# A change to a kernel

A Trainium2 kernel in Tile for eight cores. Each change is traced through the code before it is run; then its result is given, and at the end why.

## The inputs

From the reference program:

~~~python
kernel_name = 'mk_prb_d1_jaxref_r4_faa65b'
~~~

The reference program's inputs, by name, type and shape, before any split over the cores:

~~~text
L0_attn_x: bfloat16 [16, 512, 256]
L0_attn_Wq: bfloat16 [512, 256]
L0_attn_Wkv_down: bfloat16 [64, 256]
L0_attn_Wk_up: bfloat16 [512, 64]
L0_attn_Wv_up: bfloat16 [512, 64]
L0_attn_Wo: bfloat16 [256, 512]
L0_ffn_w_gate: bfloat16 [704, 256]
L0_ffn_w_up: bfloat16 [704, 256]
L0_ffn_w_down: bfloat16 [256, 704]
~~~

## The kernel

This version passes the check below.

~~~python
import concourse.bass as bass
from concourse import mybir
from concourse.kernels.custom_comms.mesh import tile_mesh_allgather_device
from concourse.libnrt import PhysicalAddress, get_dma_mask_from_physical, logical_to_physical_core_id
F32 = mybir.dt.float32
F16 = mybir.dt.float16
BF = mybir.dt.bfloat16
I32 = mybir.dt.int32
U16 = mybir.dt.uint16
A = mybir.AluOpType
AF = mybir.ActivationFunctionType
X = mybir.AxisListType.X
ALL = ("core_a", "core_b", "hbm")
GROUPS = [list(range(8))]
NT = 8
NH = 16
P1 = 4
ET = mybir.EngineType
MANUAL = {ET.PE, ET.DVE, ET.Activation, ET.Pool, ET.SP}
MAGIC = 1.5 * 2.0**22
NORM_ON_ACT = range(0, NH, 2)
def input_shard_spec():
    return {
        "L0_attn_x": (ALL, None, None),
        "L0_ffn_w_gate": (("core_a", "core_b"), "hbm"),
        "L0_ffn_w_up": (("core_a", "core_b"), "hbm"),
        "L0_ffn_w_down": (ALL, None),
    }
def gather_on_rank0(tc, cc, recv, out, mine):
    for arm in tc.SwitchCoreId([mybir.EngineType.Pool]):
        me = arm.logical % 8
        phys = [logical_to_physical_core_id(arm.logical - me + r, arm.node_id_4, trn_type="TRN2") for r in range(8)]
        masks = [get_dma_mask_from_physical(p, phys[0]) for p in phys]
        to = PhysicalAddress.from_phys(phys[0])
        cc.remote_dma(out[:, me], mine, remote_sem=recv, pid=to.pnc, routing_id=to.rid, dma_engine_mask=masks[me])
        if me == 0:
            cc.wait_inc(recv, sum(m.bit_count() for m in masks), acquire=[out])
def v16(ap):
    return ap.rearrange("p (b j) -> p b j", j=16)
def ajb(ap):
    return ap.rearrange("p (a j b) -> p a j b", a=4, j=16)
def bc(ap):
    return ap.rearrange("p (a b) -> p a b", a=4)[:, :, None, :].to_broadcast([128, 4, 16, 11])
def fp4_exponent(nc, y, e):
    nc.vector.tensor_scalar(e.bitcast(I32), y.bitcast(I32), 0x7F800000, None, A.bitwise_and)
    nc.vector.tensor_scalar(e, e, 1.0, MAGIC, A.max, A.mult)
def fp4_grid(nc, y, e, y3, out, scale_bc):
    nc.gpsimd.tensor_tensor(y, y, e, A.add)
    nc.gpsimd.tensor_tensor(y, y, e, A.subtract)
    nc.gpsimd.tensor_tensor(out, y3, scale_bc, A.mult)
def kernel(tc, ins, outs):
    nc = tc.nc
    out = outs[0]
    x = ins["L0_attn_x"]
    with (
        tc.sbuf_pool(name="const", bufs=1) as cp,
        tc.sbuf_pool(name="work", bufs=2) as wp,
        tc.sbuf_pool(name="pexp", bufs=3) as ep,
        tc.psum_pool(name="psA", bufs=2) as pA,
        tc.psum_pool(name="psB", bufs=3) as pB,
        tc.psum_pool(name="psC", bufs=3) as pC,
        tc.manual_schedule(engines=MANUAL),
    ):
        due, clock = [], [0]
        def later(n, f, *a):
            due.append((clock[0] + n, f, a))
        def tick():
            now = [d for d in due if d[0] <= clock[0]]
            due[:] = [d for d in due if d[0] > clock[0]]
            for _, f, a in now:
                f(*a)
            clock[0] += 1
        xb = cp.tile([128, NT, 256], BF, name="xb")
        xf = x[:, :, :].rearrange("b (t p) d -> p (b t) d", p=128)
        nc.sync.dma_start(out=xb[:, 0:2, :], in_=xf[:, 0:2, :])
        nc.scalar.dma_start(out=xb[:, 2:4, :], in_=xf[:, 2:4, :])
        wkv = cp.tile([64, 256], BF, name="wkv")
        nc.scalar.dma_start(out=wkv[:], in_=ins["L0_attn_Wkv_down"][:, :])
        wk = cp.tile([128, 4, 64], BF, name="wk")
        nc.scalar.dma_start(out=wk[:], in_=ins["L0_attn_Wk_up"][:, :].rearrange("(k p) m -> p k m", p=128))
        wq = cp.tile([128, 4, 256], BF, name="wq")
        nc.scalar.dma_start(out=wq[:], in_=ins["L0_attn_Wq"][:, :].rearrange("(k p) m -> p k m", p=128))
        for i in range(2, 4):
            nc.sync.dma_start(out=xb[:, 2 * i : 2 * i + 2, :], in_=xf[:, 2 * i : 2 * i + 2, :])
        wgu = cp.tile([88, 4, 128], BF, name="wgu")
        nc.sync.dma_start(out=wgu[:, 0:2, :], in_=ins["L0_ffn_w_gate"][:, :].rearrange("(h p) c -> p h c", p=88))
        nc.sync.dma_start(out=wgu[:, 2:4, :], in_=ins["L0_ffn_w_up"][:, :].rearrange("(h p) c -> p h c", p=88))
        wd = cp.tile([32, 704], BF, name="wd")
        nc.sync.dma_start(out=wd[:], in_=ins["L0_ffn_w_down"][:, :])
        wv = cp.tile([128, 4, 64], BF, name="wv")
        nc.sync.dma_start(out=wv[:], in_=ins["L0_attn_Wv_up"][:, :].rearrange("(k p) m -> p k m", p=128))
        wo = cp.tile([128, 2, 512], BF, name="wo")
        nc.sync.dma_start(out=wo[:], in_=ins["L0_attn_Wo"][:, :].rearrange("(k p) m -> p k m", p=128))
        warm = cp.tile([128, 512], BF, name="warm")
        nc.vector.memset(warm[:], 0.0)
        mhalf = cp.tile([128, 4], F32, name="mhalf")
        nc.vector.memset(mhalf[:], -0.5)
        idf = cp.tile([128, 128], F32, name="idf")
        nc.gpsimd.memset(idf[:], 0.0)
        nc.gpsimd.affine_select(
            out=idf[:], in_=idf[:], compare_op=A.not_equal, fill=1.0, base=0,
            pattern=[[-1, 128]], channel_multiplier=1,
        )
        idh = cp.tile([128, 128], F16, name="idh")
        idb = cp.tile([128, 128], BF, name="idb")
        dummy = cp.tile([128, 4], F32, name="dummy")
        nc.scalar.activation(dummy[:], mhalf[:], AF.Exp)
        LT = [cp.tile([128, 1024], F16, name=f"LT{i}") for i in range(2)]
        QA = [cp.tile([128, 8, 512], F16, name=f"QA{i}") for i in range(2)]
        LR = [slice(0, 64), slice(64, 128)]
        ZR = [slice(64, 128), slice(0, 64)]
        OR = [slice(64, 65), slice(0, 1)]
        for i in range(2):
            eng = (nc.vector, nc.gpsimd)[i]
            eng.memset(LT[i][ZR[i], :], 0.0)
            eng.memset(LT[i][OR[i], :], -1.0)
            for g in (0, 4):
                eng.memset(QA[i][ZR[i], g : g + 4, :], 0.0)
        Ln = cp.tile([128, NT, 65], F16, name="Ln")
        nc.gpsimd.memset(Ln[:, :, 64:65], 1.0)
        def warm_up(n):
            for _ in range(n):
                pwm = pB.tile([128, 512], F32, name="pwm", tag="B")
                nc.tensor.matmul(pwm[:], warm[:, 0:128], warm[:], start=True, stop=True)
        st = cp.tile([128, NT, 6], F32, name="st")
        mv = cp.tile([128, NT, 2], F32, name="mv")
        rstd = cp.tile([128, NT], F32, name="rstd")
        nmean = cp.tile([128, NT], F32, name="nmean")
        xn = cp.tile([128, NT, 256], F16, name="xn")
        xn32 = cp.tile([128, NT, 256], F32, name="xn32")
        xnT = cp.tile([128, 2, 1024], F16, name="xnT")
        def ln_stats(t):
            nc.vector.bn_stats(st[:, t, :], xb[:, t, :])
            nc.vector.bn_aggr(mv[:, t, :], st[:, t, :])
        def ln_rstd(hb):
            sl = slice(4 * hb, 4 * hb + 4)
            nc.vector.tensor_scalar(rstd[:, sl], mv[:, sl, 1], 1e-5, None, A.add)
            nc.gpsimd.tensor_tensor(rstd[:, sl], rstd[:, sl], mhalf[:], A.pow)
        def ln_xn(t):
            nc.vector.tensor_scalar(xn[:, t, :], xb[:, t, :], mv[:, t, 0:1], rstd[:, t : t + 1], A.subtract, A.mult)
        def ln_nmean(hb):
            sl = slice(4 * hb, 4 * hb + 4)
            nc.vector.scalar_tensor_tensor(nmean[:, sl], mv[:, sl, 0], -1.0, rstd[:, sl], A.mult, A.mult)
        def xn_transpose(hb):
            ts = range(4 * hb, 4 * hb + 4)
            for k in range(2):
                pt = pC.tile([128, 4, 128], F16, name="pt", tag="C")
                for t in ts:
                    nc.tensor.transpose(pt[:, t - 4 * hb, :], xn[:, t, k * 128 : k * 128 + 128], idh[:])
                nc.scalar.copy(xnT[:, k, hb * 512 : hb * 512 + 512], pt[:].rearrange("p a b -> p (a b)"))
        wkvT = cp.tile([128, 2, 128], F16, name="wkvT")
        Mw = cp.tile([128, 2, 4, 128], F16, name="Mw")
        def weights_qk():
            pw = pC.tile([128, 2, 64], BF, name="pw", tag="C")
            for k in range(2):
                nc.tensor.transpose(pw[:, k, :], wkv[:, k * 128 : k * 128 + 128], idb[0:64, 0:64])
            nc.scalar.copy(wkvT[:, :, 0:64], pw[:])
            nc.scalar.copy(wkvT[:, :, 64:128], pw[:])
            for par in range(2):
                pm = pA.tile([128, 2, 4, 64], F32, name="pm", tag="A")
                for mt in range(2):
                    for pr in range(4):
                        nc.tensor.matmul(
                            pm[:, mt, pr, :],
                            wq[64 * par : 64 * par + 64, pr, mt * 128 : mt * 128 + 128],
                            wk[64 * par : 64 * par + 64, pr, :],
                            start=True, stop=True,
                        )
                nc.scalar.mul(Mw[:, :, :, 64 * par : 64 * par + 64], pm[:], 0.125)
        def latents(b):
            tk = slice(b * 512, b * 512 + 512)
            pl = pA.tile([128, 512], F32, name="pl", tag="A")
            for k in range(2):
                nc.tensor.matmul(pl[:], wkvT[:, k, :], xnT[:, k, tk], start=(k == 0), stop=(k == 1))
            nc.vector.tensor_copy(LT[0][0:64, tk], pl[0:64, :])
            nc.scalar.copy(LT[1][64:128, tk], pl[64:128, :])
        def latents_n(b):
            pn = pA.tile([128, 4, 64], F32, name="pn", tag="A")
            for t in range(4):
                for k in range(2):
                    nc.tensor.matmul(
                        pn[:, t, :], xnT[:, k, (4 * b + t) * 128 : (4 * b + t + 1) * 128], wkvT[:, k, 0:64],
                        start=(k == 0), stop=(k == 1),
                    )
            nc.scalar.copy(Ln[:, 4 * b : 4 * b + 4, 0:64], pn[:])
        def queries(g):
            b, pr = divmod(g, 4)
            pq = pC.tile([128, 512], F32, name="pq", tag="C")
            for k in range(2):
                nc.tensor.matmul(
                    pq[:], Mw[:, k, pr, :], xnT[:, k, b * 512 : b * 512 + 512], start=(k == 0), stop=(k == 1)
                )
            nc.scalar.copy(QA[0][0:64, g, :], pq[0:64, :])
            nc.scalar.copy(QA[1][64:128, g, :], pq[64:128, :])
        wguq = cp.tile([88, 4, 128], F16, name="wguq")
        wdq = cp.tile([32, 704], F16, name="wdq")
        wsend = cp.tile([128, 544], F16, name="wsend")
        wall = cp.tile([128, 8, 544], F16, name="wall")
        nc.gpsimd.memset(wsend[64:128, 512:544], 0.0)
        wspec = {
            "gu": (88, 32, wgu[:].rearrange("p a b -> p (a b)")),
            "d": (32, 44, wd[:]),
        }
        wst = {}
        for tag, (P, NB, _) in wspec.items():
            F = NB * 16
            wst[tag] = [
                cp.tile([P, n], F32, name=f"w{i}_{tag}") for i, n in enumerate((NB, NB, F, F))
            ]
        def wq_scale(tag):
            P, NB, w = wspec[tag]
            am = wst[tag][0]
            nc.vector.tensor_reduce(am[:], v16(w), X, A.max, apply_absolute_value=True)
        def wq_inv(tag):
            am, iv, _, _ = wst[tag]
            nc.vector.tensor_scalar(am[:], am[:], 1.0 / 6.0, 1e-12, A.mult, A.max)
            nc.vector.reciprocal(iv[:], am[:])
        def wq_ratio(tag):
            P, NB, w = wspec[tag]
            am, iv, y, _ = wst[tag]
            nc.vector.tensor_scalar(iv[:], iv[:], 1.0 - 2.0**-22, None, A.mult)
            nc.gpsimd.tensor_tensor(v16(y[:]), v16(w), iv[:, :, None].to_broadcast([P, NB, 16]), A.mult)
        def wq_grid(tag):
            am, _, y, e = wst[tag]
            fp4_exponent(nc, y[:], e[:])
            if tag == "gu":
                fp4_grid(
                    nc, y[:], e[:], v16(y[:]), v16(wguq[:].rearrange("p a b -> p (a b)")),
                    am[:, :, None].to_broadcast([88, 32, 16]),
                )
            else:
                fp4_grid(
                    nc, y[:], e[:], y[:].rearrange("p (a b j) -> p a b j", a=4, j=16),
                    wdq[:].rearrange("p (a j b) -> p a b j", a=4, j=16),
                    am[:].rearrange("p (a b) -> p a b", a=4)[:, :, :, None].to_broadcast([32, 4, 11, 16]),
                )
        def send_gu():
            pg = pC.tile([128, 4, 88], F16, name="pg", tag="C")
            for i in range(4):
                nc.tensor.transpose(pg[:, i, :], wguq[:, i, :], idh[0:88, 0:88])
            nc.vector.tensor_copy(
                wsend[:, 0:352].rearrange("p (m j b) -> p m j b", m=2, j=16),
                pg[:].rearrange("p a b -> p (a b)").rearrange("p (m b j) -> p m j b", m=2, j=16),
            )
        def send_d():
            pd = pC.tile([128, 6, 32], F16, name="pd", tag="C")
            for c in range(6):
                n = 128 if c < 5 else 64
                nc.tensor.transpose(pd[0:n, c, :], wdq[:, c * 128 : c * 128 + n], idh[0:32, 0:32])
            ds = wsend[:, 352:544].rearrange("p (c o) -> p c o", c=6)
            nc.vector.tensor_copy(ds[:, 0:5, :], pd[:, 0:5, :])
            nc.vector.tensor_copy(ds[0:64, 5, :], pd[0:64, 5, :])
            later(1, send_all)
        def send_all():
            tile_mesh_allgather_device(tc, wall[:], wsend[:], "R p f -> S p R f", replica_groups=GROUPS)
        wak = wall[:].rearrange("p (a k) n -> p a k n", k=2)
        def w_up(m, k, hf):
            return wak[:, 2 * hf : 2 * hf + 2, k, 176 * m : 176 * m + 176]
        def w_down(c):
            return wall[:, :, 352 + 32 * c : 384 + 32 * c]
        woT = cp.tile([128, 4, 256], BF, name="woT")
        BT = cp.tile([128, 4, 256], F16, name="BT")
        def weights_vo(step):
            if step == 0:
                pwo = pC.tile([128, 4, 256], BF, name="pwo", tag="C")
                for dt_ in range(4):
                    for ot in range(2):
                        nc.tensor.transpose(
                            pwo[:, dt_, ot * 128 : ot * 128 + 128], wo[:, ot, dt_ * 128 : dt_ * 128 + 128], idb[:]
                        )
                nc.scalar.copy(woT[:], pwo[:])
                return
            half = step - 1
            pb = pC.tile([128, 2, 256], F32, name="pb", tag="C")
            for par in range(2):
                ps = slice(64 * par, 64 * par + 64)
                for i in range(2):
                    pr = 2 * half + i
                    nc.tensor.matmul(pb[ps, i, :], wv[ps, pr, :], woT[ps, pr, :], start=True, stop=True)
            nc.scalar.copy(BT[:, 2 * half : 2 * half + 2, :], pb[:])
        xq = cp.tile([128, NT, 256], F16, name="xq")
        xqT = cp.tile([128, 2, 1024], F16, name="xqT")
        def normal_x(t2):
            for t in (t2, t2 + 1):
                nc.scalar.activation(
                    xn32[:, t, :], xb[:, t, :], AF.Identity, bias=nmean[:, t : t + 1], scale=rstd[:, t : t + 1]
                )
        fl = "p t (b j) -> p (t b) j"
        def quant_x(t2):
            d3 = xn32[:, t2 : t2 + 2, :].rearrange(fl, j=16)
            am = wp.tile([128, 32], F32, name="am_x")
            nc.vector.tensor_reduce(am[:], d3, X, A.max, apply_absolute_value=True)
            later(1, quant_x1, t2, d3, am)
        def quant_x1(t2, d3, am):
            nc.vector.tensor_scalar(am[:], am[:], 1.0 / 6.0, 1e-12, A.mult, A.max)
            later(1, quant_x2, t2, d3, am)
        def quant_x2(t2, d3, am):
            iv = wp.tile([128, 32], F32, name="iv_x")
            nc.vector.reciprocal(iv[:], am[:])
            y = wp.tile([128, 512], F32, name="y_x")
            nc.gpsimd.tensor_tensor(v16(y[:]), d3, iv[:, :, None].to_broadcast([128, 32, 16]), A.mult)
            later(3, quant_x3, t2, am, y)
        def quant_x3(t2, am, y):
            e = wp.tile([128, 512], F32, name="e_x")
            fp4_exponent(nc, y[:], e[:])
            fp4_grid(
                nc, y[:], e[:], v16(y[:]), xq[:, t2 : t2 + 2, :].rearrange(fl, j=16),
                am[:, :, None].to_broadcast([128, 32, 16]),
            )
            later(6, xq_transpose, t2)
        def xq_transpose(t2):
            px = pC.tile([128, 2, 2, 128], F16, name="px", tag="C")
            for i in range(2):
                for k in range(2):
                    nc.tensor.transpose(px[:, k, i, :], xq[:, t2 + i, k * 128 : k * 128 + 128], idh[:])
            nc.scalar.copy(xqT[:, :, t2 * 128 : t2 * 128 + 256], px[:].rearrange("p k t c -> p k (t c)"))
        On = cp.tile([128, NT, 512], F16, name="On")
        OT = cp.tile([128, 4, 1024], F16, name="OT")
        mcs, PTs, pos_ = {}, {}, {}
        def head(h):
            g, par = divmod(h, 2)
            return g, par, g // 4, g % 4
        def s_max(h, qt):
            g, par, b, pr = head(h)
            if par == 0 and qt == 0:
                mcs[g] = wp.tile([128, 2, 4], F16, name="mc", bufs=3)
            ps = pB.tile([128, 512], F32, name="ps", tag="B")
            nc.tensor.matmul(
                ps[:], QA[par][:, g, qt:512:4], LT[par][:, b * 512 : b * 512 + 512], start=True, stop=True
            )
            return g, par, qt, ps
        def s_max_reduce(g, par, qt, ps):
            nc.vector.tensor_reduce(mcs[g][:, par, qt : qt + 1], ps[:], X, A.max)
            if qt == 3:
                nc.sync.dma_start(out=QA[par][OR[par], g, :], in_=mcs[g][:, par, :])
        def scores(h, kt):
            g, par, b, pr = head(h)
            if kt == 0:
                PTs[h] = ep.tile([128, 4, 512], F16, name="PT")
            sT = pA.tile([128, 512], F32, name="sT", tag="A")
            ks = slice((4 * b + kt) * 128, (4 * b + kt) * 128 + 128)
            nc.tensor.matmul(sT[:], LT[par][:, ks], QA[par][:, g, :], start=True, stop=True)
            nc.scalar.activation(PTs[h][:, kt, :], sT[:], AF.Exp)
        def av(h, qt):
            g, par, b, pr = head(h)
            if qt == 0:
                pos_[h] = pC.tile([128, 4, 65], F32, name="po", tag="C")
            for kt in range(4):
                nc.tensor.matmul(
                    pos_[h][:, qt, :], PTs[h][:, kt, qt * 128 : qt * 128 + 128], Ln[:, 4 * b + kt, :],
                    start=(kt == 0), stop=(kt == 3),
                )
            if qt == 3:
                rl = wp.tile([128, 4], F32, name="rl")
                nc.vector.reciprocal(rl[:], pos_[h][:, :, 64])
                later(1, norm, h, rl)
        def norm(h, rl):
            g, par, b, pr = head(h)
            po = pos_[h]
            hh = 2 * pr + par
            if h in NORM_ON_ACT:
                for q in range(4):
                    nc.scalar.mul(On[:, 4 * b + q, hh * 64 : hh * 64 + 64], po[:, q, 0:64], rl[:, q : q + 1])
            else:
                nc.vector.tensor_tensor(
                    On[:, 4 * b : 4 * b + 4, hh * 64 : hh * 64 + 64], po[:, :, 0:64],
                    rl[:, :, None].to_broadcast([128, 4, 64]), A.mult,
                )
            if h % 2 == 1:
                later(2, o_transpose, h // 2)
        def o_transpose(g):
            b, pr = divmod(g, 4)
            pot = pC.tile([128, 4, 128], F16, name="pot", tag="C")
            for qt in range(4):
                nc.tensor.transpose(pot[:, qt, :], On[:, 4 * b + qt, pr * 128 : pr * 128 + 128], idh[:])
            nc.scalar.copy(OT[:, pr, b * 512 : b * 512 + 512], pot[:].rearrange("p a b -> p (a b)"))
        def scores2(s, i):
            qh, h = s // 8, 8 + s % 8
            g, par, b, pr = head(h)
            if i == 0:
                PTs[NH + s] = ep.tile([128, 4, 256], F16, name="PT2")
            pool, tag = (pA, "A") if s < 6 or i == 0 else (pB, "B")
            sT = pool.tile([128, 2, 256], F32, name="sT2", tag=tag)
            for k in range(2):
                ks = slice((4 + 2 * i + k) * 128, (4 + 2 * i + k) * 128 + 128)
                nc.tensor.matmul(
                    sT[:, k, :], LT[par][:, ks], QA[par][:, g, 256 * qh : 256 * qh + 256], start=True, stop=True
                )
            nc.scalar.activation(PTs[NH + s][:, 2 * i : 2 * i + 2, :], sT[:], AF.Exp)
        def av2(s, i):
            qh, hh_ = s // 8, s % 8
            if i == 0:
                pos_[NH + s] = pC.tile([128, 2, 65], F32, name="po2", tag="C")
            po = pos_[NH + s]
            for kt in range(4):
                nc.tensor.matmul(
                    po[:, i, :], PTs[NH + s][:, kt, i * 128 : i * 128 + 128], Ln[:, 4 + kt, :],
                    start=(kt == 0), stop=(kt == 3),
                )
            if i == 1:
                rl = wp.tile([128, 2], F32, name="rl2")
                nc.vector.reciprocal(rl[:], po[:, :, 64])
                later(1, norm2, s, rl)
        def norm2(s, rl):
            qh, hh_ = s // 8, s % 8
            po = pos_[NH + s]
            t0 = 4 + 2 * qh
            if s % 2 == 0:
                for q in range(2):
                    nc.scalar.mul(On[:, t0 + q, hh_ * 64 : hh_ * 64 + 64], po[:, q, 0:64], rl[:, q : q + 1])
            else:
                nc.vector.tensor_tensor(
                    On[:, t0 : t0 + 2, hh_ * 64 : hh_ * 64 + 64], po[:, :, 0:64],
                    rl[:, :, None].to_broadcast([128, 2, 64]), A.mult,
                )
                later(2, o_transpose2, s % 8 // 2, qh)
        def o_transpose2(pr, qh):
            t0 = 4 + 2 * qh
            pot = pC.tile([128, 2, 128], F16, name="pot2", tag="C")
            for q in range(2):
                nc.tensor.transpose(pot[:, q, :], On[:, t0 + q, pr * 128 : pr * 128 + 128], idh[:])
            nc.scalar.copy(OT[:, pr, t0 * 128 : t0 * 128 + 256], pot[:].rearrange("p a b -> p (a b)"))
        hh = cp.tile([128, NT, 704], F16, name="hh")
        mine = cp.tile([128, NT, 256], BF, name="mine")
        acc = cp.tile([128, 2, 256], F32, name="acc")
        hqT_s = {}
        hq_s = [cp.tile([128, 768], BF, name=f"hq{i}") for i in range(3)]
        for i in range(3):
            nc.gpsimd.memset(hq_s[i][:, 704:768], 0.0)
        def ffn_up(t, hf):
            pgu = []
            for m, pool, tag in ((0, pA, "A"), (1, pC, "C")):
                p2 = pool.tile([128, 2, 176], F32, name="p2" + tag, tag=tag)
                for k in range(2):
                    nc.tensor.matmul(
                        p2[:], xqT[:, k, t * 128 : t * 128 + 128], w_up(m, k, hf), start=(k == 0), stop=(k == 1)
                    )
                pgu.append(p2)
            sg = wp.tile([128, 2, 176], F32, name="sg", bufs=3)
            nc.scalar.activation(sg[:], pgu[0][:], AF.Silu)
            later(1, ffn_h, t, hf, sg, pgu)
        def ffn_h(t, hf, sg, pgu):
            nc.vector.scalar_tensor_tensor(
                hh[:, t, 352 * hf : 352 * hf + 352].rearrange("p (a n) -> p a n", a=2),
                sg[:], 2.0**-7, pgu[1][:], A.mult, A.mult,
            )
        def ffn_quant(t):
            hm = wp.tile([128, 44], F32, name="hm", bufs=3)
            nc.vector.tensor_reduce(
                hm[:], hh[:, t, :].rearrange("p (a j b) -> p a b j", a=4, j=16), X, A.max, apply_absolute_value=True
            )
            later(1, ffn_quant1, t, hm)
        def ffn_quant1(t, hm):
            nc.vector.tensor_scalar(hm[:], hm[:], 2.0**21 / 6.0, 1e-12 * 2.0**14, A.mult, A.max)
            hi = wp.tile([128, 44], F32, name="hi", bufs=3)
            nc.vector.reciprocal(hi[:], hm[:])
            later(1, ffn_quant2, t, hm, hi)
        def ffn_quant2(t, hm, hi):
            hi16 = wp.tile([128, 44], F16, name="hi16", bufs=3)
            nc.vector.tensor_scalar(hi16[:], hi[:], 128.0, 60000.0, A.mult, A.min)
            yh = wp.tile([128, 704], F16, name="yh", bufs=3)
            nc.vector.tensor_tensor(ajb(yh[:]), ajb(hh[:, t, :]), bc(hi16[:]), A.mult)
            later(1, ffn_quant3, t, hm, yh)
        def ffn_quant3(t, hm, yh):
            yu = yh[:].bitcast(U16)
            nc.vector.tensor_scalar(yu, yu, 255, None, A.add)
            nc.vector.tensor_scalar(yu, yu, 0xFE00, None, A.bitwise_and)
            nc.gpsimd.tensor_tensor(ajb(hq_s[t % 3][:, 0:704]), ajb(yh[:]), bc(hm[:]), A.mult)
        def hq_transpose(t):
            pht = pC.tile([128, 6, 128], BF, name="pht", tag="C")
            for c in range(6):
                nc.tensor.transpose(pht[:, c, :], hq_s[t % 3][:, c * 128 : c * 128 + 128], idb[:])
            hqT = wp.tile([128, 6, 128], BF, name="hqT", bufs=4)
            if t < 5:
                nc.scalar.copy(hqT[:], pht[:])
            else:
                nc.vector.tensor_copy(hqT[:], pht[:])
            hqT_s[t] = hqT
        def ffn_down(t, prs):
            hqT = hqT_s.pop(t)
            pf = pC.tile([128, 256], F32, name="pf", tag="C")
            nc.tensor.matmul(pf[:], idb[:], xb[:, t, :], start=True, stop=False)
            for pr in prs:
                nc.tensor.matmul(pf[:], OT[:, pr, t * 128 : t * 128 + 128], BT[:, pr, :], start=False, stop=False)
            pf3 = pf[:].rearrange("p (r o) -> p r o", r=8)
            for c in range(6):
                nc.tensor.matmul(pf3, hqT[:, c, :], w_down(c), start=False, stop=(c == 5))
            if len(prs) == 4:
                nc.scalar.copy(mine[:, t, :], pf[:])
            else:
                nc.scalar.copy(acc[:, t - 6, :], pf[:])
        def attn_out(t, prs):
            pf = pC.tile([128, 256], F32, name="pf2", tag="C")
            for pr in prs:
                nc.tensor.matmul(
                    pf[:], OT[:, pr, t * 128 : t * 128 + 128], BT[:, pr, :], start=(pr == prs[0]), stop=(pr == prs[-1])
                )
            nc.vector.tensor_tensor(mine[:, t, :], pf[:], acc[:, t - 6, :], A.add)
        of = out[:, :, :].rearrange("(r b) (t p) d -> p r b t d", r=8, p=128)
        CH = ((0, 2), (2, 2), (4, 2), (6, 1), (7, 1))
        evs = {t0: cp.tile([128, 8, n, 256], BF, name=f"every{t0}") for t0, n in CH}
        def clear_out():
            for e in evs.values():
                nc.gpsimd.memset(e[:].bitcast(F32), 0.0)
        def send_out(i):
            t0, n = CH[i]
            gather_on_rank0(tc, cc, cc.sems[i], evs[t0][:], mine[:, t0 : t0 + n, :])
            if t0 < 6:
                later(6, store_out, i)
            else:
                store_out(i)
        def store_out(i):
            t0, n = CH[i]
            for t in range(n):
                nc.sync.dma_start(out=of[:, :, t0 // 4, t0 % 4 + t, :], in_=evs[t0][:, :, t, :])
        maxes = [(h, qt) for h in range(NH) for qt in range(4)]
        pend = []
        def next_max(n=1):
            for _ in range(n):
                if maxes:
                    pend.append(s_max(*maxes.pop(0)))
        def reduce_max(n=2):
            for _ in range(n):
                if pend:
                    s_max_reduce(*pend.pop(0))
        warm_up(12)
        nc.vector.tensor_copy(idb[:], idf[:])
        nc.vector.tensor_copy(idh[:], idf[:])
        weights_qk()
        warm_up(4)
        for t in range(4):
            ln_stats(t)
        ln_rstd(0)
        wq_scale("gu")
        for t in range(4):
            ln_xn(t)
        xn_transpose(0)
        wq_inv("gu")
        wq_scale("d")
        wq_ratio("gu")
        wq_inv("d")
        wq_ratio("d")
        latents(0)
        queries(0)
        next_max(3)
        ln_nmean(0)
        reduce_max(1)
        queries(1)
        next_max(1)
        latents_n(0)
        reduce_max(1)
        next_max(1)
        normal_x(0)
        reduce_max(1)
        next_max(1)
        reduce_max(1)
        next_max(1)
        later(0, wq_grid, "gu")
        later(1, wq_grid, "d")
        later(0, queries, 2)
        later(4, queries, 3)
        for t in range(4, 8):
            later(t - 3, ln_stats, t)
        later(5, ln_rstd, 1)
        later(8, ln_nmean, 1)
        for t in range(4, 8):
            later(6 + (t - 4) // 2, ln_xn, t)
        later(9, xn_transpose, 1)
        later(11, latents, 1)
        later(12, latents_n, 1)
        later(14, queries, 4)
        later(8, send_gu)
        later(11, send_d)
        for n in range(4):
            if n:
                later((0, 3, 9, 12)[n], normal_x, 2 * n)
            later((2, 5, 10, 13)[n], quant_x, 2 * n)
        for h in range(P1):
            for i in range(4):
                scores(h, i)
                reduce_max()
                if i == 3:
                    for qt in range(4):
                        later(2 + qt, av, h, qt)
                tick()
                next_max()
        later(4, clear_out)
        for t in range(NT):
            for hf in range(2):
                ffn_up(t, hf)
                reduce_max()
                tick()
                if (2 * t + hf) % 4 != 3:
                    next_max()
        for n in range(1, 4):
            later((1, 4, 8, 12)[n], queries, 4 + n)
        for n in range(3):
            later((16, 18, 20)[n], weights_vo, n)
        with tc.collective(replica_groups=GROUPS, shared_outs=[e[:] for e in evs.values()], sems=len(CH)) as cc:
            for t in range(NT):
                q = (1, 6, 11, 16, 20, 24, 28, 32)[t]
                later(q, ffn_quant, t)
                later(q + 7, hq_transpose, t)
                d = (25, 27, 29, 31, 38, 39, 42, 46)[t]
                later(d, ffn_down, t, range((4, 4, 4, 4, 4, 4, 1, 2)[t]))
                if t in (1, 3, 5):
                    later(d + 1, send_out, t // 2)
            for h in range(P1, 8):
                for i in range(4):
                    scores(h, i)
                    reduce_max()
                    if i == 3:
                        for qt in range(4):
                            later(2 + qt, av, h, qt)
                    tick()
                    next_max()
            for s in range(16):
                for i in range(2):
                    scores2(s, i)
                    reduce_max()
                    if i == 1:
                        for q in range(2):
                            later(2 + q, av2, s, q)
                    tick()
                    next_max()
            while due:
                tick()
            for t in (6, 7):
                attn_out(t, range(1 if t == 6 else 2, 4))
                send_out(t - 3)
~~~

## The check

Each version is built for the chip and then run in the instruction-level simulator with its race detector on. The run must end, and the outputs must be finite and agree with the reference within bounds. A version can fail by a data race, a semaphore race, a deadlock, NaN or inf, wrong values, a read of memory that it has not written, or a refusal by the build. The simulator fills memory that was never written with NaN and refuses most reads of bytes that still belong to an earlier tile. Tile gives a tile its slot at its first write; tiles of one tag take their slots in the order in which the code first writes them, while other ready work may be reordered; a deadlock over slots is found when the kernel is built. The race detector takes semaphore waits and drains, with what follows from them, as order. Queue order serves between TensorE's matmuls and transposes, except in the row-tile case below; on another engine it does not order a compute instruction's write after an earlier compute instruction's read, whatever the distance. It also counts as data races, when nothing orders them, two engines on one PSUM bank and 32-partition quadrant, reads included; two matmuls from different row tiles of one tiling mode into one bank and quadrant; and two Pool instructions in which different Q7 cores both read or both write the same 16 partitions, the cores being counted from each operand's start partition. A wait on an engine's compute instruction covers its earlier compute instructions. Most reads of SBUF or PSUM bytes last written under another tensor's name are refused, padding included.

## Change 1, to the kernel above

~~~diff
--- before.py
+++ after.py
@@ -18,7 +18,7 @@
 ET = mybir.EngineType
 MANUAL = {ET.PE, ET.DVE, ET.Activation, ET.Pool, ET.SP}
 MAGIC = 1.5 * 2.0**22
-NORM_ON_ACT = range(0, NH, 2)
+NORM_ON_ACT = range(NH)
 def input_shard_spec():
     return {
         "L0_attn_x": (ALL, None, None),
@@ -103,6 +103,8 @@
         )
         idh = cp.tile([128, 128], F16, name="idh")
         idb = cp.tile([128, 128], BF, name="idb")
+        mone = cp.tile([128, 44], F32, name="mone")
+        nc.vector.memset(mone[:], -1.0)
         dummy = cp.tile([128, 4], F32, name="dummy")
         nc.scalar.activation(dummy[:], mhalf[:], AF.Exp)
         LT = [cp.tile([128, 1024], F16, name=f"LT{i}") for i in range(2)]
@@ -405,7 +407,7 @@
             qh, hh_ = s // 8, s % 8
             po = pos_[NH + s]
             t0 = 4 + 2 * qh
-            if s % 2 == 0:
+            if s < 12:
                 for q in range(2):
                     nc.scalar.mul(On[:, t0 + q, hh_ * 64 : hh_ * 64 + 64], po[:, q, 0:64], rl[:, q : q + 1])
             else:
@@ -413,6 +415,7 @@
                     On[:, t0 : t0 + 2, hh_ * 64 : hh_ * 64 + 64], po[:, :, 0:64],
                     rl[:, :, None].to_broadcast([128, 2, 64]), A.mult,
                 )
+            if s % 2 == 1:
                 later(2, o_transpose2, s % 8 // 2, qh)
         def o_transpose2(pr, qh):
             t0 = 4 + 2 * qh
@@ -422,7 +425,7 @@
             nc.scalar.copy(OT[:, pr, t0 * 128 : t0 * 128 + 256], pot[:].rearrange("p a b -> p (a b)"))
         hh = cp.tile([128, NT, 704], F16, name="hh")
         mine = cp.tile([128, NT, 256], BF, name="mine")
-        acc = cp.tile([128, 2, 256], F32, name="acc")
+        acc = cp.tile([128, 4, 256], F32, name="acc")
         hqT_s = {}
         hq_s = [cp.tile([128, 768], BF, name=f"hq{i}") for i in range(3)]
         for i in range(3):
@@ -453,14 +456,12 @@
         def ffn_quant1(t, hm):
             nc.vector.tensor_scalar(hm[:], hm[:], 2.0**21 / 6.0, 1e-12 * 2.0**14, A.mult, A.max)
             hi = wp.tile([128, 44], F32, name="hi", bufs=3)
-            nc.vector.reciprocal(hi[:], hm[:])
-            later(1, ffn_quant2, t, hm, hi)
-        def ffn_quant2(t, hm, hi):
+            nc.gpsimd.tensor_tensor(hi[:], hm[:], mone[:], A.pow)
             hi16 = wp.tile([128, 44], F16, name="hi16", bufs=3)
-            nc.vector.tensor_scalar(hi16[:], hi[:], 128.0, 60000.0, A.mult, A.min)
+            nc.gpsimd.tensor_scalar(hi16[:], hi[:], 128.0, 60000.0, A.mult, A.min)
             yh = wp.tile([128, 704], F16, name="yh", bufs=3)
-            nc.vector.tensor_tensor(ajb(yh[:]), ajb(hh[:, t, :]), bc(hi16[:]), A.mult)
-            later(1, ffn_quant3, t, hm, yh)
+            nc.gpsimd.tensor_tensor(ajb(yh[:]), ajb(hh[:, t, :]), bc(hi16[:]), A.mult)
+            later(3, ffn_quant3, t, hm, yh)
         def ffn_quant3(t, hm, yh):
             yu = yh[:].bitcast(U16)
             nc.vector.tensor_scalar(yu, yu, 255, None, A.add)
@@ -488,14 +489,18 @@
             if len(prs) == 4:
                 nc.scalar.copy(mine[:, t, :], pf[:])
             else:
-                nc.scalar.copy(acc[:, t - 6, :], pf[:])
+                nc.scalar.copy(acc[:, t - 4, :], pf[:])
+        pf2s = {}
         def attn_out(t, prs):
-            pf = pC.tile([128, 256], F32, name="pf2", tag="C")
+            if prs[0] == 0:
+                pf2s[t] = pC.tile([128, 256], F32, name="pf2", tag="C")
+            pf = pf2s[t]
             for pr in prs:
                 nc.tensor.matmul(
-                    pf[:], OT[:, pr, t * 128 : t * 128 + 128], BT[:, pr, :], start=(pr == prs[0]), stop=(pr == prs[-1])
-                )
-            nc.vector.tensor_tensor(mine[:, t, :], pf[:], acc[:, t - 6, :], A.add)
+                    pf[:], OT[:, pr, t * 128 : t * 128 + 128], BT[:, pr, :], start=(pr == 0), stop=(pr == 3)
+                )
+            if prs[-1] == 3:
+                nc.vector.tensor_tensor(mine[:, t, :], pf[:], acc[:, t - 4, :], A.add)
         of = out[:, :, :].rearrange("(r b) (t p) d -> p r b t d", r=8, p=128)
         CH = ((0, 2), (2, 2), (4, 2), (6, 1), (7, 1))
         evs = {t0: cp.tile([128, 8, n, 256], BF, name=f"every{t0}") for t0, n in CH}
@@ -597,14 +602,20 @@
         for n in range(3):
             later((16, 18, 20)[n], weights_vo, n)
         with tc.collective(replica_groups=GROUPS, shared_outs=[e[:] for e in evs.values()], sems=len(CH)) as cc:
-            for t in range(NT):
-                q = (1, 6, 11, 16, 20, 24, 28, 32)[t]
+            for i in range(NT):
+                t = (i + 4) % 8
+                q = (1, 4, 8, 12, 15, 18, 21, 24)[i]
                 later(q, ffn_quant, t)
-                later(q + 7, hq_transpose, t)
-                d = (25, 27, 29, 31, 38, 39, 42, 46)[t]
-                later(d, ffn_down, t, range((4, 4, 4, 4, 4, 4, 1, 2)[t]))
-                if t in (1, 3, 5):
+                later(q + 8, hq_transpose, t)
+                d = (12, 15, 19, 23, 26, 29, 32, 35)[i]
+                later(d, ffn_down, t, range(4 if t < 4 else 0))
+                if t in (1, 3):
                     later(d + 1, send_out, t // 2)
+            later(38, attn_out, 4, range(4))
+            later(39, attn_out, 5, range(4))
+            later(40, send_out, 2)
+            later(46, attn_out, 6, range(2))
+            later(47, attn_out, 7, range(2))
             for h in range(P1, 8):
                 for i in range(4):
                     scores(h, i)
@@ -626,5 +637,5 @@
             while due:
                 tick()
             for t in (6, 7):
-                attn_out(t, range(1 if t == 6 else 2, 4))
+                attn_out(t, range(2, 4))
                 send_out(t - 3)
~~~

### Trace

1. Hunks in diff order.
- `NORM_ON_ACT = range(NH)`: heads passed to `norm` (h 0 to 7) are normalised on ACT instead of alternating with DVE.
- `mone` [128,44] F32, filled with -1.0 by DVE.
- `norm2`: ACT for `s < 12`, DVE for 12 to 15. `o_transpose2` is still queued for odd s.
- `acc` grows from 2 to 4 rows.
- `ffn_quant1` and `ffn_quant2` are merged. The reciprocal becomes a Pool pow; the hi16 and yh operations move to Pool; `ffn_quant3` comes 3 ticks later.
- `ffn_down` stores to `acc[:, t - 4]` when `len(prs) != 4`. `attn_out` keeps `pf2` in `pf2s` across calls (pool pC, tag "C", 3 slots).
- The schedule runs t in the order 4,5,6,7,0,1,2,3, with new ticks. `attn_out` is queued at 38, 39, 46, 47 and `send_out(2)` at 40.
- The final loop uses `range(2, 4)` for t = 6 and 7.

2. Operands of the Pool chain. hm, mone, hi, hi16, yh and hh are all SBUF, so the ban on Pool touching PSUM is not met. `mone` is written whole, 44 columns, before any use. hm is at least 1e-12·2^14, so hm^-1 is finite, and hi16 is clipped at 60000, below the fp16 maximum. The Pool steps are separate tracked instructions, and `ffn_quant3` on DVE follows yh in program order.

3. Does the new t order break `hq_s[t % 3]`? Slots in order: 4→1, 5→2, 6→0, 7→1, 0→0, 1→1, 2→2, 3→0. A write is issued at q+4 and its transpose at q+8.
- t=6 (q=8): write 12, transpose 16. t=0 (q=15): write 19. 19 is after 16.
- t=7 (q=12): write 16, transpose 20. t=1 (q=18): write 22.
- t=0: transpose 23. t=3 (q=24): write 28.
Every reuse is issued after the earlier read, so tracked WAR covers it.

4. hqT has 4 slots. Transposes fall at 9,12,16,20,23,26,29,32 and downs at 12,15,19,23,26,29,32,35. At most two are live. hm lives from q to q+4 with starts at least 3 apart, so two of its 3 slots are in use.

5. Is OT ready for `ffn_down(0, range(4))` at 26? Ticks count from entry to the collective block. h=7, i=3 is at clock 15; `av` runs at 17 to 20, `norm` at 21, `o_transpose` at 23. `weights_vo` runs at 16, 18 and 20. Both OT and BT are written by 26.

6. Is OT ready for `attn_out(4)` at 38? In the s loop the clock is 16 + 2s + i. s=7, i=1 is 31; `av2` at 33 and 34, `norm2` at 35, `o_transpose2` at 37. That serves 38 and 39. For 46: s=11 gives 39, then 41, 42, 43, and the transpose at 45. The inputs are written in program order. acc rows 0 to 3 are written at 12, 15, 19 and 23, long before their reads.

7. Does holding `pf2` leave enough slots of tag C? `pC` has `bufs=3`, and po2, pot2, pf and pf2 all share tag "C". `attn_out(6, range(2))` at tick 46 and `attn_out(7, range(2))` at tick 47 each first-write a pf2. Each pf2's last accesses are the `range(2, 4)` matmuls and the DVE add in the loop after `while due: tick()`. From tick 47 two of three slots are therefore taken to the end.

8. The C tiles written after that, by hand:
- s=13, i=1: clock 43; `av2` at 45 and 46, `norm2` at 47, `o_transpose2` at 49.
- s=14, i=1: clock 45; `av2` at 47 and 48, `norm2` at 49.
- s=15, i=1: clock 47; `av2` at 49 and 50, `norm2` at 51, `o_transpose2` at 53.
Tick 47 runs `attn_out(7)` (queued first), `av2(14,0)`, `norm2(13)`. po2(14) needs the slot of po2(13). Its last reader is `norm2(13)` on DVE, which depends only on earlier PE work, so PE is let through.

9. Tick 49. `av2(15,0)` was queued at clock 47 before `tick()`; `o_transpose2` of s=13 was queued inside tick 47 by `norm2(13)`; `norm2(14)` was queued inside tick 48. The order is therefore `av2(15,0)`, `o_transpose2(1, 1)`, `norm2(14)`. po2(15) takes the slot of po2(14) once DVE has run `norm2(14)`, whose inputs precede on PE. The three slots now hold pf2[6], pf2[7] and po2(15).

10. Next on PE is the first transpose into pot2 for s=13, a first write under tag C. Which slot can it get? pf2[6] and pf2[7] are freed only after the final `attn_out`, later on PE. po2(15) is freed only after `norm2(15)` at 51, which needs `av2(15,1)` at tick 50, also later on PE. All three releases lie behind the waiting transpose.

11. Could `av2(15,1)` be moved ahead of the transpose? It writes an existing tile, so slot order alone would not forbid it. But `tc.manual_schedule(engines=MANUAL)` names `ET.PE`; the visible meaning is that PE keeps the written order. How that scheduler is implemented is not printed. With PE in order the wait is a cycle: pot2 waits for po2(15), po2(15) waits for `av2(15,1)`, and `av2(15,1)` waits behind pot2.

12. Did the version before avoid this? There pf2 was created and consumed inside one `attn_out` call after all ticks, so at tick 49 only po2(14) or po2(15) and one pot2 were live. The long hold is new.

13. Remaining places: the bank of each pf2 holds only its own group, so no other `first_mm` clears its bits. `start=(pr == 0)` and `stop=(pr == 3)` frame one accumulation over both calls. `send_out(2)` at 40 follows the two DVE adds at 38 and 39. No second fault shows there.

14. Weighing: values and orderings in the rescheduled FFN close. The slot cycle at tick 49 holds on every timing if PE keeps program order, and it would be found when slots are allotted at the build. The forecast is a deadlock over the slots of tag C; the only doubt is whether PE work may be reordered.

Verdict before the run: it deadlocks (chance of passing: 8 in 100).

### Result

The version deadlocked.

~~~text
concourse.bass_interp.DeadlockException: Deadlock detected!
Tile pot2_3590 (needed by I-3591, InstMatmult from kernel.py::424) is waiting for a slot of tag 'C' of pool 'psC' (bufs=3); all of that tag's slots are held by pf2_3555, pf2_3570, po2_3585.
If the tiles on a line above must be live at the same time, raise bufs= for their tag or give some of them another tag.
Core 0, ins I-3592, InstMatmult from kernel.py::424 deadlocked waiting for instruction I-3591, InstMatmult from kernel.py::424 to start in instruction I-3592
Core 0, ins I-3593, InstTensorCopy from kernel.py::425 deadlocked waiting for instruction I-3592, InstMatmult from kernel.py::424 to complete in instruction I-3593
Core 0, ins I-3593, InstTensorCopy from kernel.py::425 deadlocked waiting for instruction I-3591, InstMatmult from kernel.py::424 to complete in instruction I-3593
Core 0, ins I-3595, InstMatmult from kernel.py::398 deadlocked waiting for instruction I-3592, InstMatmult from kernel.py::424 to start in instruction I-3595
Core 0, ins I-3596, InstMatmult from kernel.py::398 deadlocked waiting for instruction I-3595, InstMatmult from kernel.py::398 to start in instruction I-3596
Core 0, ins I-3597, InstMatmult from kernel.py::398 deadlocked waiting for instruction I-3596, InstMatmult from kernel.py::398 to start in instruction I-3597
Core 0, ins I-3600, InstReciprocal from kernel.py::404 deadlocked waiting for instruction I-3598, InstMatmult from kernel.py::398 to complete in instruction I-3600
Core 0, ins I-3601, InstTensorTensor from kernel.py::414 deadlocked waiting for instruction I-3600, InstReciprocal from kernel.py::404 to complete in instruction I-3601
Core 0, ins I-3601, InstTensorTensor from kernel.py::414 deadlocked waiting for instruction I-3598,
~~~

## Trying a fix

Steps 9 and 10 found it: `pot2_3590`, needed by the transpose I-3591, waits while `pf2_3555`, `pf2_3570` and `po2_3585` hold all three slots of tag C. The two long-held pf2 tiles need slots elsewhere; tag B is nearly idle by tick 46.

~~~diff
--- before.py
+++ after.py
@@ -494,5 +494,5 @@
         def attn_out(t, prs):
             if prs[0] == 0:
-                pf2s[t] = pC.tile([128, 256], F32, name="pf2", tag="C")
+                pf2s[t] = pB.tile([128, 256], F32, name="pf2", tag="B")
             pf = pf2s[t]
             for pr in prs:
~~~

Tag C keeps only po2 and pot2 at tick 49. The 64 score maxima are used up before tick 30, so from tick 46 tag B holds only pf2[6], the last sT2 from `scores2(15, 1)` and pf2[7]: three tiles for three slots. PSUM stays at eight banks. No other accumulation shares a bank with a held `pf2`. A fault hidden behind the build deadlock, such as a race in the moved Pool work, is the remaining risk. Chance of passing: 88 in 100.

The patched version passed the check.

The patched version passed, so the run confirms that moving the pf2 tiles frees tag C; it was not run on a chip. The patch cures the fault for the check and keeps all of change 1, giving up spare tag B slots. The forecast's "holds only pf2[6]" is false: `sT2` from `scores2(14, 1)`, written at clock 45, may still be held. `pf2[7]` then waits for its `Exp`, which needs no later PE work.

## Why change 1 failed

The deciding rule is the one the message states: a tile waits while all of its tag's slots are held. How long they are held comes from the code, where the releases lie behind the waiting transpose on PE. Before the change each `pf2` was written and read inside one `attn_out` call after all ticks, so no `pf2` stayed open across ticks.

On a chip. The build stops while the instructions are being ordered, so no program exists and nothing reaches a chip.

The trace in hindsight. The forecast of a deadlock was right. Step 10 decided it, and steps 7 to 9 give ticks that recount correctly.

Step 12 is false in "only po2(14) or po2(15) and one pot2 were live". At tick 49 `norm2(14)` is written after `av2(15,0)` and after the transpose, so po2(14), po2(15) and pot2 may all be held: three tiles, which `bufs=3` just fits. In the changed version, where `norm2(14)` runs on DVE, the third slot is not essential: `norm2(14)` frees po2(14) without any later PE work, so two slots suffice there, and the held pf2 tiles leave only one.

Step 9 is false in `o_transpose2(1, 1)`: for s=13, `s % 8 // 2` is 2, so the call is `o_transpose2(2, 1)`. The slot count is unaffected.

Step 11 rested on an unprinted scheduler. The message settles it: an `av2` matmul waits for a transpose on the same engine to start. The trace named no second fault, and the patched version showed none.

To carry over. When a change keeps a tile open across scheduled ticks and the engines keep the written order, count at each later first write of its tag the other tiles whose release needs work written later on the engine that makes that write; there must be fewer of them than `bufs`.
